# A change to a kernel

A Trainium2 kernel in raw Bass. Each change is traced through the code before it is run; then its result is given, and at the end why.

## The inputs

The reference program's inputs, by name, type and shape:

~~~text
x: float32 [32, 64, 512]
ctx_4096: float32 [32, 64, 512]
L0_xattn_wq: float32 [512, 4096]
L0_xattn_wk: float32 [512, 1024]
L0_xattn_wv: float32 [512, 1024]
L0_xattn_wo: float32 [4096, 512]
L0_ffn_W0: bfloat16 [1792, 512]
L0_ffn_bias0: bfloat16 [1792]
L0_ffn_W1: bfloat16 [512, 1792]
L0_ffn_bias1: bfloat16 [512]
L1_xattn_Wq: float32 [512, 512]
L1_xattn_Wk: float32 [512, 128]
L1_xattn_Wv: float32 [512, 128]
L1_xattn_Wo: float32 [512, 512]
L1_ffn_weight: float32 [512, 512]
L1_ffn_bias: float32 [512]
L1_ffn_centroids: float32 [64, 512]
L1_ffn_assignments: int32 [512]
~~~

## The kernel

This version passes the check below. Parts that the changes do not touch are left out, as marked.

~~~python
import math
import concourse.bass as bass
from concourse import mybir
from contextlib import ExitStack
F32 = mybir.dt.float32
F16 = mybir.dt.float16
BF16 = mybir.dt.bfloat16
U32 = mybir.dt.uint32
I32 = mybir.dt.int32
ALU = mybir.AluOpType
ACT = mybir.ActivationFunctionType
AX = mybir.AxisListType
P = 128
BATCH, SEQ, DIM = 32, 64, 512
TOKENS = BATCH * SEQ
TILES = TOKENS // P
KC = DIM // P
BLOCK = 512
BLOCKS = TOKENS // BLOCK
BT = BLOCK // P
# ... lines 21 to 24 left out
INNER = 1792
IC = INNER // P
NQ = 448
CLUSTERS = 64
THRESHOLD, TEMPERATURE = 0.01, 0.1
EPS = 1e-5
FP8_MAX, AMAX_MIN = 448.0, 1e-4
# ... lines 32 to 84 stand in the diff
    with stack:
        def sb(where, name, shape, dt):
            return where.enter_context(nc.sbuf_tensor(name, shape, dt))
        def pb(where, name, shape=(P, 512)):
            return where.enter_context(nc.psum_tensor(name, list(shape), F32))
        def sem(where, name):
            return where.enter_context(nc.semaphore(name))
        X = sb(stack, "X", [P, TILES, DIM], F32)
        ident = sb(stack, "ident", [P, P], F32)
        CT = sb(stack, "CT", [P, 2, KC, TOKENS], F16)
        rstd = sb(stack, "rstd", [P, TILES], F32)
        nmr = sb(stack, "nmr", [P, TILES], F32)
        bn = sb(stack, "bn", [P, TILES, 6], F32)
        mv = sb(stack, "mv", [P, TILES, 2], F32)
        var_eps, root, guess, work = (sb(stack, n, [P, TILES], F32) for n in ("var_eps", "root", "guess", "ln_work"))
        stat, var_ready, root_ready, ln_step, stats_ready = (
            sem(stack, n) for n in ("stat", "var_ready", "root_ready", "ln_step", "stats_ready"))
        LN_STEPS = 6
        PARTS = {0: BLOCKS, 1: BLOCKS, 2: BLOCKS, 3: TILES // 2}
# ... lines 104 to 108 left out
        def ln_moments(dve, use, part):
            per, s, at = ln_part(use, part)
            for i in range(per):
                dve.bn_stats(bn[:, i, :], X[:, part * per + i, :]).then_inc(stat, 1)
            if not (isinstance(at, int) and at == 0):
                dve.wait_ge(stats_ready, at)
            for i in range(per):
                dve.wait_ge(stat, part * per + (use * TILES + i + 1))
# ... lines 117 to 119 left out
            dve.tensor_scalar(var_eps[:, s], mv[:, 0:per, 1], EPS, None, ALU.add).then_inc(var_ready, 1)
# ... lines 121 to 142 left out
                act.wait_ge(var_ready, at + 1)
                act.activation(root[:, s], var_eps[:, s], ACT.Sqrt).then_inc(root_ready, 1)
        ln = (ln_stats_vector, ln_stats_scalar, stats_ready, parts_before)
        w0t_scope = stack.enter_context(ExitStack())
        ffn0_scope = stack.enter_context(ExitStack())
# ... lines 148 to 154 stand in the diff
            dve.wait_ge(stats_ready, parts_before(1) + part + 1)
            for i in range(part * BT, (part + 1) * BT):
                dve.tensor_scalar(XB[:, i, :, :].rearrange("p c t -> p (c t)"), X[:, i, :], rstd[:, i:i + 1], nmr[:, i:i + 1],
                                  ALU.mult, ALU.add).then_inc(xb_done, 1)
        def amax_x(dve, part):
            for i in range(part * BT, (part + 1) * BT):
                dve.wait_ge(xb_done, i + 1)
                last = dve.tensor_reduce(xa[:, i, :], XB[:, i, :, :], AX.X, ALU.max, apply_absolute_value=True)
            last.then_inc(xa_done, 1)
# ... lines 164 to 182 stand in the diff
            pool.wait_ge(x_sems["xq_done"], 1)
            pool.tensor_tensor(QX, VX, xs[:, 0, :].unsqueeze(2).to_broadcast([P, KC, P]), ALU.mult).then_inc(x_sems["xqs_done"], 1)
        first_x = (first_x_scalar, first_x_vector, first_x_pool)
        ahead_of_ffn0 = (W0T, XB, w0_ld, x_pieces, lambda act, part: ln_stats_scalar(act, 1, (part,)))
        NQH = REP * HEAD0
# ... lines 188 to 194 left out
        xt_scope = stack.enter_context(ExitStack())
        SQ, at = piece(bits16(W0T), 0, (KC, NQH), F32)
        SKV, at = piece(bits16(W0T), at, (KC, 2, HEAD0), F32)
        SO, at = piece(bits16(W0T), at, (REP, DIM), F32)
        WS1, at = piece(bits16(W0T), at, (2, 2, DIM), F16)
# ... lines 200 to 202 left out
        weight_sems0 = {n: sem(stack, "a0_" + n) for n in "sq_ld skv_ld so_ld qkv_hi qkv_lo".split()}
# ... lines 204 to 210 left out
        def high_q(act, g):
            act.wait_ge(W["sq_ld"], g * 16 + 16)
            act.activation(WQ[:, 0, :, :], SQ[:, :, :], ACT.Copy, scale=WEIGHT_SCALE).then_inc(W["qkv_hi"], 1)
# ... lines 214 to 224 left out
        SQ1, at = piece(bits16(W0T), 0, (KC, DIM), F32)
        SKV1, at = piece(bits16(W0T), at, (KC, 2, P), F32)
        SO1, at = piece(bits16(W0T), at, (REP, DIM), F32)
        ld1 = {n: sem(stack, "n1_" + n) for n in "sq_ld skv_ld so_ld".split()}
        SW, at = piece(bits16(W0T), 0, (4, DIM), F32)
        SC, at = piece(bits16(W0T), at, (DIM,), F32)
        BI, at = piece(bits16(W0T), at, (DIM,), F32)
        AS, at = piece(bits16(W0T), at, (DIM,), I32)
# ... lines 233 to 246 left out
        XT = sb(xt_scope, "XT", [P, 2, KC, TOKENS], F16)
        w0t = nc.dram_tensor("w0t", [P, 2 * KC * INNER], F16, kind="Internal").ap()
        w1t = nc.dram_tensor("w1t", [P, 2 * IC * DIM], F16, kind="Internal").ap()
        with ExitStack() as ph:
            CS = sb(ph, "CS", [P, TILES, DIM], F32)
            XN = sb(ph, "XN", [P, 2, DIM], F32)
# ... lines 253 to 274 left out
            def _(pool):
                pool.memset(ident[:, :], 0.0).then_inc(ident_ready, 1)
                pool.wait_ge(ident_ready, 1)
                pool.affine_select(out=ident[:, :], in_=ident[:, :], compare_op=ALU.not_equal, fill=1.0,
                                   base=0, pattern=[[-1, P]], channel_multiplier=1).then_inc(ident_ready, 1)
# ... lines 280 to 286 left out
            def _(pe):
                pe.wait_ge(ident_ready, 2)
                for n, (x_too, i) in enumerate(UNITS):
                    if not x_too:
                        if i % BT == 0:
                            pe.wait_ge(c_ld[i // BT], 16)
                        src = CS[:, i, :]
                    else:
                        pe.wait_ge(xn_ready, i + 1)
                        src = XN[:, i % 2, :]
# ... lines 297 to 307 left out
            def _(act):
                for n in range(2 * TILES):
# ... lines 310 to 312 left out
                    act.activation(dst(n, 0), bank(n), ACT.Copy).then_inc(hi_done, 1)
# ... lines 314 to 316 left out
            def _(dve):
                for n in range(2 * TILES):
                    if n % (2 * BT) == 0:
                        ln_stats_vector(dve, 0, (n // (2 * BT),), x_ld)
                    dve.wait_ge(hi_done, n + 1)
                    dve.tensor_tensor(dst(n, 1), bank(n), dst(n, 0), ALU.subtract).then_inc(lo_done, 1)
                low_q(dve, 0)
                low_kv(dve, 0)
# ... lines 325 to 331 stand in the diff
        ffn1(nc, sb, pb, sem, X, ident, rstd, nmr, (ln_moments, ln_scales) + ln[1:], (SW, SC, BI, AS), ld2, out)
def attention0(nc, sb, pb, sem, X, ident, XT, CT, w0, w1, w0t_dram, w1t_dram, ahead_of_ffn0,
               weights, weight_sems, loads, splits, piece, bits16, VW, first_x):
    exp_scale = float(HEAD0) ** -0.5
    with ExitStack() as ph:
        W0T, XB, w0_ld, x_pieces, stats_x = ahead_of_ffn0
# ... lines 338 to 340 left out
        WO = sb(ph, "WO", [P, 2, REP, DIM], F16)
        QT = sb(ph, "QT", [P, 2, BB, REP, SEQ], F16)
        KT = sb(ph, "KT", [P, 2, BB, SEQ], F16)
        V = sb(ph, "V", [P, 2, BT, 2, HEAD0], F16)
        E = sb(ph, "E", [P, 2, BB, SEQ], F32)
        ST = sb(ph, "ST", [P, 3, 2, BB], F32)
        PT = sb(ph, "PT", [P, 2, BT, REP * SEQ], F16)
        OT = sb(ph, "OT", [P, 2, REP, BLOCK], F16)
        words = bits16(XB)
# ... lines 350 to 356 stand in the diff
        tv = [pb(ph, f"tv{i}") for i in range(2)]
# ... lines 358 to 364 stand in the diff
        PREP = ((1, 0, 8), (2, 8, 16))
        def prepared(t, last):
            return [] if last else [(n, lo, hi) for n, (at, lo, hi) in enumerate(PREP) if at == t]
        def n_of(g, t, per, c):
            return g * (SPG * per) + (t * per + c)
        @block.sync
        def _(sp):
            with sp.Fori(0, GROUPS - 1) as g:
                sp.dma_start(WB[:, 0:8, :].rearrange("p (t c) k -> p t (c k)", t=2),
                             w0[bass.ds(g * 256, 256), :].rearrange("(t p) k -> p t k", p=P)).then_inc(S["wb_ld"], 16)
                sp.dma_start(WB[:, 8:16, :].rearrange("p (t c) k -> p t (c k)", t=4),
                             w1[:, bass.ds(g * 256, 256)].rearrange("(t p) k -> p t k", p=P)).then_inc(S["wb_ld"], 16)
                sp.wait_ge(S["qkv_lo"], g * 2 + 2)
                load_qkv(sp, g + 1)
                sp.wait_ge(S["wt_lo"], g * 4 + 4)
                sp.dma_start(w0t_dram.rearrange("p (s c n) -> p s c n", s=2, c=KC)[:, :, :, bass.ds(g * 256, 256)],
                             WS0[:, :, :, :]).then_inc(S["w_st"], 16)
                sp.dma_start(w1t_dram.rearrange("p (s c n) -> p s c n", s=2, c=IC)[:, :, bass.ds(g * 2, 2), :],
                             WS1[:, :, :, :]).then_inc(S["w_st"], 16)
                sp.wait_ge(S["w_st"], g * 32 + 32)
# ... lines 385 to 390 left out
        def _(pool):
            pool.memset(V[:, :, :, :, :], 0.0).then_inc(S["zeroed"], 1)
            with pool.Fori(0, GROUPS - 1) as g:
                for n, (t, lo, hi) in enumerate(PREP):
                    v = VW[:, n, 0:hi - lo, :]
                    pool.wait_ge(S["wsum"], g * 2 + (n + 1))
                    pool.tensor_tensor(v, v, MW[:, 0:hi - lo, :], ALU.subtract).then_inc(S["wq_done"], 1)
                    pool.wait_ge(S["wq_done"], g * 2 + (n + 1))
                    pool.tensor_tensor(v, v, ws[:, lo:hi].unsqueeze(2).to_broadcast([P, hi - lo, P]), ALU.mult).then_inc(S["wqs_done"], 1)
            first_x[2](pool)
        @block.tensor
        def _(pe):
            def project(g, t, units):
                for u in units:
# ... lines 405 to 410 left out
                    if u < 5:
                        for n, (k, (a, b)) in enumerate([(k, ab) for ab in PASSES for k in range(KC)]):
                            w = WQ[:, a, k, u * HEAD0:(u + 1) * HEAD0] if u < 4 else WKV[:, a, k, 0, :]
                            src = XT if u < 4 else CT
# ... lines 415 to 469 left out
            def group(g, last):
                for t in range(SPG):
                    nxt = (g, t + 1) if t < SPG - 1 else (g + 1, 0)
# ... lines 473 to 477 left out
                    split = prepared(t - 1, last)
# ... lines 479 to 485 left out
                    for n, lo, hi in split:
                        pe.wait_ge(S["wt_lo"], g * 4 + hi // 4)
# ... lines 488 to 502 left out
        def w_bank(u, lo):
            return xp[u - lo // 4][:, :].rearrange("p (c n) -> p c n", c=4 if u < 2 else 2)
        def w_out(part, u):
            return WS0[:, part, :, u * P:(u + 1) * P] if u < 2 else WS1[:, part, :, (u - 2) * 256:(u - 1) * 256]
        @block.scalar
        def _(act):
# ... lines 509 to 515 stand in the diff
                    act.wait_ge(S["wt_done"], g * 4 + (u + 1))
                    act.activation(w_out(0, u), w_bank(u, lo), ACT.Copy, scale=WEIGHT_SCALE).then_inc(S["wt_hi"], 1)
            def high(g, t, units):
                for u in units:
                    act.wait_ge(S["pj_done"], n_of(g, t, 6, u + 1))
                    if u < 4:
                        act.activation(QT[:, 0, :, u, :], q_bank(u), ACT.Copy, scale=UNSCALE).then_inc(S["pj_hi"], 1)
                    elif u == 4:
                        act.activation(KT[:, 0, :, :], q_bank(u), ACT.Copy, scale=UNSCALE).then_inc(S["pj_hi"], 1)
                    else:
                        act.activation(V[0:64, 0, :, 0, :], v_bank(0), ACT.Copy, scale=UNSCALE)
                        act.activation(V[64:128, 0, :, 1, :], v_bank(1), ACT.Copy, scale=UNSCALE).then_inc(S["pj_hi"], 1)
            def group(g, last):
                for t in range(SPG):
                    nxt = (g, t + 1) if t < SPG - 1 else (g + 1, 0)
                    more = not (last and t == SPG - 1)
                    for jp in range(2):
                        act.wait_ge(S["sub_done"], n_of(g, t, 2, jp + 1))
                        act.activation(E[:, jp, :, :], E[:, jp, :, :], ACT.Exp, scale=exp_scale).then_inc(S["exp_done"], 1)
# ... lines 535 to 542 left out
                    for i in range(2):
                        act.wait_ge(S["tp_done"], n_of(g, t, 2, i + 1))
                        act.activation(PT[:, 0, 2 * i:2 * i + 2, :], tv[i][:, :].rearrange("p (i n) -> p i n", i=2),
                                       ACT.Copy).then_inc(S["tp_hi"], 1)
# ... lines 547 to 550 left out
                    if t == 0:
                        act.wait_ge(S["so_ld"], g * 16 + 16)
                        act.wait_ge(S["xp_done"], g * (SPG * 4) + 1)
                        act.activation(WO[:, 0, :, :], SO[:, :, :], ACT.Copy, scale=WEIGHT_SCALE).then_inc(S["o_hi"], 1)
                    if more:
                        high(*nxt, (4,))
                    for i in range(BT):
                        act.wait_ge(S["pv_done"], n_of(g, t, 4, i + 1))
                        act.activation(o_out(0, i), o_bank(i), ACT.Copy).then_inc(S["ot_hi"], 1)
# ... lines 560 to 572 left out
        def _(dve):
            def low(g, t, u):
                dve.wait_ge(S["pj_hi"], n_of(g, t, 6, u + 1))
                if u < 5:
                    to = (QT[:, 1, :, u, :], QT[:, 0, :, u, :]) if u < 4 else (KT[:, 1, :, :], KT[:, 0, :, :])
                    dve.scalar_tensor_tensor(out=to[0], in0=q_bank(u), scalar=UNSCALE, in1=to[1],
                                             op0=ALU.mult, op1=ALU.subtract).then_inc(S["pj_lo"], 1)
                else:
                    for h in range(2):
                        rows = slice(h * 64, (h + 1) * 64)
                        last = dve.scalar_tensor_tensor(out=V[rows, 1, :, h, :], in0=v_bank(h), scalar=UNSCALE,
                                                        in1=V[rows, 0, :, h, :], op0=ALU.mult, op1=ALU.subtract)
                    last.then_inc(S["pj_lo"], 1)
            def scale_weights(g):
# ... lines 587 to 603 stand in the diff
                    dve.scalar_tensor_tensor(out=w_out(1, u), in0=w_bank(u, lo), scalar=WEIGHT_SCALE, in1=w_out(0, u),
                                             op0=ALU.mult, op1=ALU.subtract).then_inc(S["wt_lo"], 1)
            def scores_less_max(g, t, jp):
                s3 = sc[jp][:, :].rearrange("p (b k) -> p b k", b=BB)
                dve.wait_ge(S["sc_done"], n_of(g, t, 2, jp + 1))
                dve.reduce_max(ST[:, 0, jp, :], s3, AX.X).then_inc(S["max_done"], 1)
                dve.wait_ge(S["max_done"], n_of(g, t, 2, jp + 1))
                dve.tensor_tensor(E[:, jp, :, :], s3, ST[:, 0, jp, :].unsqueeze(2).to_broadcast([P, BB, SEQ]),
                                  ALU.subtract).then_inc(S["sub_done"], 1)
            def normalise(g, t, jp):
                at = n_of(g, t, 2, jp + 1)
                dve.wait_ge(S["exp_done"], at)
                dve.reduce_sum(ST[:, 1, jp, :], E[:, jp, :, :], AX.X).then_inc(S["sum_done"], 1)
# ... lines 617 to 619 left out
                dve.tensor_tensor(E[:, jp, :, :], E[:, jp, :, :], ST[:, 2, jp, :].unsqueeze(2).to_broadcast([P, BB, SEQ]),
                                  ALU.mult).then_inc(S["p_done"], 1)
            def group(g, last):
                for t in range(SPG):
                    nxt = (g, t + 1) if t < SPG - 1 else (g + 1, 0)
# ... lines 625 to 636 left out
                    if more:
                        low(*nxt, 2)
                    x_ahead(0)
                    if more:
                        low(*nxt, 3)
                    x_ahead(1)
                    for i in range(2):
                        dve.wait_ge(S["tp_hi"], n_of(g, t, 2, i + 1))
                        dve.tensor_tensor(PT[:, 1, 2 * i:2 * i + 2, :], tv[i][:, :].rearrange("p (i n) -> p i n", i=2),
                                          PT[:, 0, 2 * i:2 * i + 2, :], ALU.subtract).then_inc(S["tp_lo"], 1)
                    for p in prepared(t - 1, last):
                        low_weights(g, *p)
                    if more:
                        low(*nxt, 4)
                    x_ahead(2)
                    for i in range(BT):
                        dve.wait_ge(S["ot_hi"], n_of(g, t, 4, i + 1))
                        dve.tensor_tensor(o_out(1, i), o_bank(i), o_out(0, i), ALU.subtract).then_inc(S["ot_lo"], 1)
                    if t == 0:
                        dve.wait_ge(S["o_hi"], g + 1)
                        dve.scalar_tensor_tensor(out=WO[:, 1, :, :], in0=SO[:, :, :], scalar=WEIGHT_SCALE, in1=WO[:, 0, :, :],
# ... lines 658 to 665 stand in the diff
                    for p in prepared(t, last):
                        weights_to_grid(g, *p)
                    for i in range(BT):
                        if t == 0 and i == 2 and not last:
                            scale_weights(g)
                        dve.wait_ge(S["xp_done"], n_of(g, t, 4, i + 2))
                        xt = X[:, t * BT + i, :]
                        dve.scalar_tensor_tensor(out=xt, in0=xp[i % 2][:, :], scalar=UNSCALE, in1=xt,
                                                 op0=ALU.mult, op1=ALU.add).then_inc(S["x_acc"], 1)
# ... lines 675 to 682 left out
            with dve.Fori(0, GROUPS - 1) as g:
                group(g, False)
            group(GROUPS - 1, True)
def ffn0(nc, sb, pb, sem, X, ident, ahead_of_ffn0, x_scales, x_buffers, x_sems, w1t_dram, b0, b1,
# ... lines 687 to 707 stand in the diff
        et = [pb(ph, f"et{i}") for i in range(2)]
# ... lines 709 to 721 stand in the diff
        def fixed(tile):
            return 2 * tile[0] + tile[1] if isinstance(tile[0], int) else None
        def live(tile):
            return fixed(tile) is None or 0 <= fixed(tile) < TILES
        def nr(tile):
            return 2 * tile[0] + tile[1]
        def count(tile, per, c):
            return tile[0] * (2 * per) + (tile[1] * per + c)
        def steps(engine, step):
            for i in range(-1, 6):
                step((0, i))
            with engine.Fori(3, TILES // 2 - 1) as p:
                step((p, 0))
                step((p, 1))
            for i in range(TILES - 2, TILES + 3):
                step((0, i))
        @block.sync
        def _(sp):
            sp.dma_start(B0[:, :], b0.partition_broadcast(1)).then_inc(S["b_ld"], 16)
            sp.dma_start(B1[:, :], b1.partition_broadcast(1)).then_inc(S["b_ld"], 16)
            sp.dma_start(W1T[:, :, :, :], w1t_dram.rearrange("p (s c n) -> p s c n", s=2, c=IC)).then_inc(S["w1_ld"], 16)
            sp.wait_ge(S["d_done"], 4 * TILES)
            load_weights1(sp)
        @block.tensor
        def _(pe):
            def first_product(i, qs):
                for q in qs:
                    if q == 0:
                        pe.wait_ge(S["xt_lo"], count(i, 1, 1))
                    if live(ahead(i, -1)):
                        pe.wait_ge(S["gelu_done"], count(i, 4, q - 3))
                    pe.matmul(db[q][:, 0:NQ], ones[:, :], B0S[:, q * NQ:(q + 1) * NQ], start=True, stop=False)
                    for n, (k, (a, b)) in enumerate([(k, ab) for ab in PASSES for k in range(KC)]):
                        last = pe.matmul(db[q][:, 0:NQ], XD[:, i[1] % 2, a, k, :], W0T[:, b, k, q * NQ:(q + 1) * NQ],
                                         start=False, stop=n == 3 * KC - 1)
                    last.then_inc(S["d_done"], 1)
            def transpose_x(i):
                pe.wait_ge(S["xqs_done"], count(i, 1, 1))
                for k in range(KC):
# ... lines 761 to 772 stand in the diff
                    pe.wait_ge(S["eb_done"], count(i, 1, 0))
                pe.matmul(eb[:, :], ones[:, :], B1S[:, :], start=True, stop=False)
                for n in range(4):
                    pe.wait_ge(S["et_lo"], count(i, 4, n + 1))
                    for c in range(*GROUP_OF[n]):
# ... lines 778 to 785 stand in the diff
                if live(old):
                    transpose_hidden(old, 0)
# ... lines 788 to 799 stand in the diff
                    first_product(i, (3,))
                if live(old):
                    if fixed(i) == 2:
                        pe.wait_ge(S["w1_ld"], 16)
                    second_product(old)
            steps(pe, step)
        def et_bank(n):
            a, b = GROUP_OF[n]
            return et[n % 2][:, 0:(b - a) * P].rearrange("p (c t) -> p c t", c=b - a)
        @block.scalar
        def _(act):
            def x_times_rec(i):
                if live(ahead(i, -1)):
                    act.wait_ge(S["xqs_done"], count(i, 1, 0))
# ... lines 814 to 829 stand in the diff
                    act.activation(DB[:, i[1] % 2, :, :].rearrange("p c t -> p (c t)")[:, q * NQ:(q + 1) * NQ],
                                   db[q][:, 0:NQ], ACT.Gelu, scale=UNSCALE).then_inc(S["gelu_done"], 1)
            def out_e(i):
                act.wait_ge(S["e_done"], count(i, 1, 1))
                act.activation(EB[:, i[1] % 2, :], eb[:, :], ACT.Copy, scale=UNSCALE).then_inc(S["eb_done"], 1)
            def high_x(i):
                act.wait_ge(S["xt_done"], count(i, 1, 1))
                act.activation(XD[:, i[1] % 2, 0, :, :], xt[:, :].rearrange("p (k t) -> p k t", k=KC), ACT.Copy).then_inc(S["xt_hi"], 1)
            def high_e(i, ns):
                for n in ns:
                    a, b = GROUP_OF[n]
                    act.wait_ge(S["et_done"], count(i, 4, n + 1))
                    act.activation(DT[:, 0, a:b, :], et_bank(n), ACT.Copy).then_inc(S["et_hi"], 1)
            def step(i):
                older, old, hidden, nxt, after = (ahead(i, by) for by in (-3, -2, -1, 1, 2))
                if live(older):
# ... lines 846 to 865 stand in the diff
                    stats_x(act, 3)
                if fixed(i) in LN_STEPS:
                    stats_scalar(act, 2, LN_STEPS[fixed(i)])
            steps(act, step)
# ... lines 870 to 896 stand in the diff
                                  ALU.subtract).then_inc(S["xt_lo"], 1)
            def low_e(i, ns):
                for n in ns:
                    a, b = GROUP_OF[n]
                    dve.wait_ge(S["et_hi"], count(i, 4, n + 1))
                    dve.tensor_tensor(DT[:, 1, a:b, :], et_bank(n), DT[:, 0, a:b, :], ALU.subtract).then_inc(S["et_lo"], 1)
            def step(i):
                old, hidden, nxt, after = (ahead(i, by) for by in (-2, -1, 1, 2))
# ... lines 905 to 922 stand in the diff
                        piece(dve, 2)
                    if fixed(i) == X3_STEPS[n]:
                        piece(dve, 3)
                for part in LN_STEPS.get(fixed(i), ()):
# ... lines 927 to 934 stand in the diff
            def quant_x(i):
                V, M = VX[:, :, :], MX[:, :, :]
                pool.wait_ge(S["xsum"], count(i, 1, 1))
                pool.tensor_tensor(V, V, M, ALU.subtract).then_inc(S["xq_done"], 1)
                if live(ahead(i, -1)):
                    pool.wait_ge(S["xt_lo"], count(i, 1, 0))
# ... lines 941 to 968 stand in the diff
    HALF = TILES // 2
    with ExitStack() as ph:
        QT = sb(ph, "QT1", [P, 2, BATCH, REP, SEQ], F16)
        KT = sb(ph, "KT1", [P, 2, TOKENS], F16)
        V = sb(ph, "V1", [P, 2, TILES, P], F16)
        WO = sb(ph, "WO1", [P, 2, REP, DIM], F16)
        mask = sb(ph, "mask", [P, GROUPS], F16)
        KM = sb(ph, "KM", [P, 2, 2, GROUPS, 2, SEQ], F16)
        km_done = sem(ph, "km_done")
        def block_keys(pool, r, t):
            for s in range(2):
                pool.tensor_tensor(KM[:, r, s, :, :, :].rearrange("p g b k -> p g (b k)"),
                                   KT[:, s, bass.ds(t * P, P)].unsqueeze(1).to_broadcast([P, GROUPS, P]),
                                   mask[:, :].unsqueeze(2).to_broadcast([P, GROUPS, P]), ALU.mult).then_inc(km_done, 1)
        with ExitStack() as part:
            WQ = sb(part, "WQ1", [P, 2, KC, REP, GROUPS, HEAD1], F16)
            WKV = sb(part, "WKV1", [P, 2, KC, 2, P], F16)
            XT = sb(part, "XT1", [P, 2, KC, TOKENS], F16)
            SQ, SKV, SO = staged
            XN = sb(part, "XN1", [P, 2, DIM], F32)
# ... lines 989 to 991 left out
            S = {n: sem(part, "n1_" + n) for n in names.split()} | loaded
# ... lines 993 to 995 left out
            def _(pool):
                pool.memset(mask[:, :], 1.0).then_inc(S["mask_done"], 1)
                for n, (step, base, cm) in enumerate(((-HEAD1, 0, 1), (HEAD1, HEAD1 - 1, -1))):
                    pool.wait_ge(S["mask_done"], n + 1)
                    pool.affine_select(out=mask[:, :], in_=mask[:, :], compare_op=ALU.is_ge, fill=0.0, base=base,
                                       pattern=[[step, GROUPS]], channel_multiplier=cm).then_inc(S["mask_done"], 1)
# ... lines 1002 to 1123 left out
        with ExitStack() as part:
# ... lines 1125 to 1140 left out
            def first(p, r):
# ... lines 1142 to 1248 left out
            def _(act):
                def place_values(p, r, t):
                    if not (isinstance(p, int) and p == 0):
                        act.wait_ge(S["ot_done"], n_of(p - 1, r, 1, 1))
                    for b in range(2):
                        for h in range(2):
                            src = V[b * 64:(b + 1) * 64, :, t, :].rearrange("p s (q h d) -> p s q h d", q=4, h=2)[:, :, :, h, :]
# ... lines 1256 to 1347 left out
def ffn1(nc, sb, pb, sem, X, ident, rstd, nmr, ln, staged, loaded, out):
# ... lines 1349 to 1351 left out
    with ExitStack() as ph:
# ... lines 1353 to 1358 left out
        ones = sb(ph, "ones", [P, P], F16)
        XN = sb(ph, "XN2", [P, 2, DIM], F32)
        XT = sb(ph, "XT2", [P, 2, 2, KC, P], F16)
# ... lines 1362 to 1376 left out
        S = {n: sem(ph, "f1_" + n) for n in names.split()} | loaded
# ... lines 1378 to 1390 left out
        def live(p):
            return not isinstance(p, int) or p < HALF
# ... lines 1393 to 1417 left out
                    pool.tensor_tensor(X[:, i, :], X[:, i, :], OM[:, i % OMS, :], ALU.add).then_inc(S["x_done"], 1)
# ... lines 1419 to 1469 left out
        def _(act):
# ... lines 1471 to 1486 left out
            def step(p):
# ... lines 1488 to 1500 left out
        def _(dve):
# ... lines 1502 to 1537 left out
            def step(p):
# ... lines 1539 to 1601 left out
~~~

## The check

Each version is built for the chip and then run in the instruction-level simulator with its race detector on. The run must end, and the outputs must be finite and agree with the reference within bounds. A version can fail by a data race, a semaphore race, a deadlock, NaN or inf, wrong values, a read of memory that it has not written, or a refusal by the build. The simulator fills memory that was never written with NaN and refuses most reads of bytes that still belong to an earlier tile.

## Change 1, to the kernel above

~~~diff
--- before.py
+++ after.py
@@ -32,53 +32,50 @@
 WEIGHT_SCALE = 64.0
 UNSCALE = 1.0 / WEIGHT_SCALE
 PASSES = ((0, 0), (0, 1), (1, 0))
-SCALE_STEPS = 16
+SCALE_STEPS = 15
 SUBNORMAL = 1.5 * 2.0 ** -6
 TO_GRID = 2.0 ** 20
-def quant_scales(dve, amax, scale, rec_hi, rec_lo, tmp, step, base):
+HALF_ULP = FP8_MAX * 2.0 ** -24
+BELOW, ABOVE = -HALF_ULP / 1.75, HALF_ULP / 1.3125
+NUDGE, WIDE = 2.0 ** -18, 12.0
+def quant_scales(dve, amax, scale, rec, tmp, step, base):
     u = lambda a: a.bitcast(U32)
-    clamped, top, rest, rem, s_hi = (tmp[:, i] for i in range(5))
+    clamped, first, top, rest, rem = (tmp[:, i] for i in range(5))
+    ts, tt = dve.tensor_scalar, dve.tensor_tensor
     stt = lambda o, a, c, b, op0, op1: dve.scalar_tensor_tensor(out=o, in0=a, scalar=c, in1=b, op0=op0, op1=op1)
     ops = (
-        lambda: dve.tensor_scalar(clamped, amax, AMAX_MIN, None, ALU.max),
-        lambda: dve.tensor_scalar(scale, clamped, 1.0 / FP8_MAX, None, ALU.mult),
-        lambda: dve.tensor_scalar(u(top), u(scale), 0xFFFFF000, None, ALU.bitwise_and),
-        lambda: dve.tensor_tensor(rest, scale, top, ALU.subtract),
+        lambda: ts(clamped, amax, AMAX_MIN, None, ALU.max),
+        lambda: ts(first, clamped, 1.0 / FP8_MAX, None, ALU.mult),
+        lambda: ts(u(top), u(first), 0xFFFFF000, None, ALU.bitwise_and),
+        lambda: tt(rest, first, top, ALU.subtract),
         lambda: stt(rem, top, -FP8_MAX, clamped, ALU.mult, ALU.add),
         lambda: stt(rem, rest, -FP8_MAX, rem, ALU.mult, ALU.add),
-        lambda: stt(scale, rem, 1.0 / FP8_MAX, scale, ALU.mult, ALU.add),
+        lambda: stt(scale, rem, 1.0 / FP8_MAX, first, ALU.mult, ALU.add),
+        lambda: tt(top, scale, first, ALU.subtract),
         lambda: dve.reciprocal(rest, scale),
-        lambda: dve.tensor_scalar(u(rec_hi), u(rest), 0xFFFFFF00, None, ALU.bitwise_and),
-        lambda: dve.tensor_scalar(u(s_hi), u(scale), 0xFFFF0000, None, ALU.bitwise_and),
-        lambda: dve.tensor_tensor(top, s_hi, rec_hi, ALU.mult),
-        lambda: dve.tensor_tensor(s_hi, scale, s_hi, ALU.subtract),
-        lambda: dve.tensor_scalar(top, top, -1.0, 1.0, ALU.mult, ALU.add),
-        lambda: dve.tensor_tensor(s_hi, s_hi, rec_hi, ALU.mult),
-        lambda: dve.tensor_tensor(top, top, s_hi, ALU.subtract),
-        lambda: dve.tensor_tensor(rec_lo, top, rest, ALU.mult),
+        lambda: stt(rem, top, -FP8_MAX, rem, ALU.mult, ALU.add),
+        lambda: tt(rem, rem, rest, ALU.mult),
+        lambda: ts(top, rem, ABOVE, WIDE, ALU.is_gt, ALU.mult),
+        lambda: stt(top, rem, BELOW, top, ALU.is_lt, ALU.subtract),
+        lambda: ts(top, top, -NUDGE, 1.0 + NUDGE / 2, ALU.mult, ALU.add),
+        lambda: tt(rec, rest, top, ALU.mult),
     )
     assert len(ops) == SCALE_STEPS
     for n, op in enumerate(ops):
         if n:
             dve.wait_ge(step, base + n)
         op().then_inc(step, 1)
-def round_to_grid(dve, V, M, sems, at):
-    bits, m_done, done = sems
+def to_grid(dve, V, M, sems, at):
+    w_done, cut, bits, m_done, done = sems
+    dve.wait_ge(w_done, at)
+    dve.tensor_scalar(V.bitcast(U32), V.bitcast(U32), 0xFFFFFF00, None, ALU.bitwise_and).then_inc(cut, 1)
+    dve.wait_ge(cut, at)
     dve.tensor_scalar(M.bitcast(U32), V.bitcast(U32), 0x7F800000, 0x00400000,
                       ALU.bitwise_and, ALU.bitwise_or).then_inc(bits, 1)
     dve.wait_ge(bits, at)
     dve.tensor_scalar(M, M, SUBNORMAL, TO_GRID, ALU.max, ALU.mult).then_inc(m_done, 1)
     dve.wait_ge(m_done, at)
     dve.tensor_tensor(V, V, M, ALU.add).then_inc(done, 1)
-def to_grid(dve, V, M, src, rec_lo, chunks, sems, at):
-    w_done, v_done = sems[:2]
-    dve.wait_ge(w_done, at)
-    for c in range(chunks):
-        last = dve.scalar_tensor_tensor(out=V[:, c, :], in0=src[:, c, :], scalar=rec_lo(c), in1=V[:, c, :],
-                                        op0=ALU.mult, op1=ALU.add)
-    last.then_inc(v_done, 1)
-    dve.wait_ge(v_done, at)
-    round_to_grid(dve, V, M, sems[2:], at)
 def fused_decoder_kernel(nc, x, ctx, wq0, wk0, wv0, wo0, w0, b0, w1, b1,
                          wq1, wk1, wv1, wo1, weight, bias, centroids, assignments, out):
     stack = ExitStack()
@@ -148,7 +145,7 @@
         W0T = sb(w0t_scope, "W0T", [P, 2, KC, INNER], F16)
         XB = sb(ffn0_scope, "XB", [P, TILES, KC, P], BF16)
         xa = sb(ffn0_scope, "xamax", [P, TILES, KC], F32)
-        xs, xh, xl = (sb(ffn0_scope, "x" + n, [P, TILES, KC], F32) for n in ("scale", "rec_hi", "rec_lo"))
+        xs, xr = (sb(ffn0_scope, "x" + n, [P, TILES, KC], F32) for n in ("scale", "rec"))
         xtmp = sb(ffn0_scope, "xtmp", [P, 5, BT, KC], F32)
         xb_done, xa_done, xstep, w0_ld = (sem(stack, n) for n in ("xb_done", "xa_done", "xstep", "w0_ld"))
         def norm_x(dve, part):
@@ -164,19 +161,18 @@
         def scales_x(dve, part):
             dve.wait_ge(xa_done, part + 1)
             s = slice(part * BT, (part + 1) * BT)
-            quant_scales(dve, xa[:, s, :], xs[:, s, :], xh[:, s, :], xl[:, s, :], xtmp, xstep, part * SCALE_STEPS)
+            quant_scales(dve, xa[:, s, :], xs[:, s, :], xr[:, s, :], xtmp, xstep, part * SCALE_STEPS)
         x_pieces = (lambda dve, part: ln_moments(dve, 1, part), lambda dve, part: ln_scales(dve, 1, part), norm_x, amax_x, scales_x)
         VW = sb(ffn0_scope, "VW", [P, 2, 8, P], F32)
         VX, MX, QX = VW[:, 0, 0:KC, :], VW[:, 0, KC:2 * KC, :], VW[:, 1, 0:KC, :]
-        x_sems = {n: sem(stack, "f0_" + n) for n in "xw_done xv_done xbits xm_done xsum xq_done xqs_done".split()}
+        x_sems = {n: sem(stack, "f0_" + n) for n in "xw_done xcut xbits xm_done xsum xq_done xqs_done".split()}
         def first_x_scalar(act):
             act.wait_ge(xstep, SCALE_STEPS)
             for k in range(KC):
-                last = act.activation(VX[:, k, :], XB[:, 0, k, :], ACT.Copy, scale=xh[:, 0, k:k + 1])
+                last = act.activation(VX[:, k, :], XB[:, 0, k, :], ACT.Copy, scale=xr[:, 0, k:k + 1])
             last.then_inc(x_sems["xw_done"], 1)
         def first_x_vector(dve):
-            to_grid(dve, VX, MX, XB[:, 0, :, :], lambda c: xl[:, 0, c:c + 1], KC,
-                    [x_sems[n] for n in ("xw_done", "xv_done", "xbits", "xm_done", "xsum")], 1)
+            to_grid(dve, VX, MX, [x_sems[n] for n in ("xw_done", "xcut", "xbits", "xm_done", "xsum")], 1)
         def first_x_pool(pool):
             pool.wait_ge(x_sems["xsum"], 1)
             pool.tensor_tensor(VX, VX, MX, ALU.subtract).then_inc(x_sems["xq_done"], 1)
@@ -325,7 +321,7 @@
         attention0(nc, sb, pb, sem, X, ident, XT, CT, w0, w1, w0t, w1t, ahead_of_ffn0,
                    weights0, weight_sems0, (load_qkv, load_o), (high_q, high_kv, low_q, low_kv), piece, bits16, VW, first_x)
         xt_scope.close()
-        ffn0(nc, sb, pb, sem, X, ident, ahead_of_ffn0, (xs, xh, xl, xstep), (VX, MX, QX), x_sems, w1t, b0, b1,
+        ffn0(nc, sb, pb, sem, X, ident, ahead_of_ffn0, (xs, xr, xstep), (VX, MX, QX), x_sems, w1t, b0, b1,
              load_weights1, ln[:2])
         ffn0_scope.close()
         attention1(nc, sb, pb, sem, X, ident, CT, rstd, nmr, ln, (SQ1, SKV1, SO1), ld1, load_weights2)
@@ -350,7 +346,7 @@
         WB, at = piece(words, 0, (16, P), BF16)
         MW, at = piece(words, at, (8, P), F32)
         WS0, at = piece(words, at, (2, KC, 2 * P), F16)
-        wa, ws, wh, wl = (sb(ph, "w" + n, [P, 16], F32) for n in ("amax", "scale", "rec_hi", "rec_lo"))
+        wa, ws, wr = (sb(ph, "w" + n, [P, 16], F32) for n in ("amax", "scale", "rec"))
         wtmp = sb(ph, "wtmp", [P, 5, 16], F32)
         sc = [pb(ph, f"sc{i}") for i in range(2)]
         pj = [pb(ph, f"pj{i}") for i in range(2)]
@@ -358,7 +354,7 @@
         xp = [pb(ph, f"xp{i}") for i in range(2)]
         names = ("zeroed o_hi o_lo sc_done pj_done tp_done pv_done xp_done "
                  "exp_done pj_hi tp_hi ot_hi max_done sub_done sum_done rcp_done p_done pj_lo tp_lo ot_lo x_acc "
-                 "wb_ld wa_done wstep ww_done wv_done wbits wm_done wsum wqs_done wq_done wt_done wt_hi wt_lo w_st")
+                 "wb_ld wa_done wstep ww_done wcut wbits wm_done wsum wqs_done wq_done wt_done wt_hi wt_lo w_st")
         S = {n: sem(ph, "a0_" + n) for n in names.split()} | weight_sems
         block = ph.enter_context(nc.Block())
         SPG = BLOCKS
@@ -509,7 +505,7 @@
             def weights_times_rec(g, n, lo, hi):
                 act.wait_ge(S["wstep"], g * SCALE_STEPS + SCALE_STEPS)
                 for c in range(lo, hi):
-                    last = act.activation(VW[:, n, c - lo, :], WB[:, c, :], ACT.Copy, scale=wh[:, c:c + 1])
+                    last = act.activation(VW[:, n, c - lo, :], WB[:, c, :], ACT.Copy, scale=wr[:, c:c + 1])
                 last.then_inc(S["ww_done"], 1)
             def high_weights(g, n, lo, hi):
                 for u in range(lo // 4, hi // 4):
@@ -587,17 +583,10 @@
                 dve.wait_ge(S["wb_ld"], g * 32 + 32)
                 dve.tensor_reduce(wa[:, :], WB[:, :, :], AX.X, ALU.max, apply_absolute_value=True).then_inc(S["wa_done"], 1)
                 dve.wait_ge(S["wa_done"], g + 1)
-                quant_scales(dve, wa[:, :], ws[:, :], wh[:, :], wl[:, :], wtmp, S["wstep"], g * SCALE_STEPS)
-            def weights_add_rest(g, n, lo, hi):
-                dve.wait_ge(S["ww_done"], g * 2 + (n + 1))
-                for c in range(hi - lo):
-                    last = dve.scalar_tensor_tensor(out=VW[:, n, c, :], in0=WB[:, lo + c, :], scalar=wl[:, lo + c:lo + c + 1],
-                                                    in1=VW[:, n, c, :], op0=ALU.mult, op1=ALU.add)
-                last.then_inc(S["wv_done"], 1)
+                quant_scales(dve, wa[:, :], ws[:, :], wr[:, :], wtmp, S["wstep"], g * SCALE_STEPS)
             def weights_to_grid(g, n, lo, hi):
-                dve.wait_ge(S["wv_done"], g * 2 + (n + 1))
-                round_to_grid(dve, VW[:, n, 0:hi - lo, :], MW[:, 0:hi - lo, :],
-                              [S[x] for x in ("wbits", "wm_done", "wsum")], g * 2 + (n + 1))
+                to_grid(dve, VW[:, n, 0:hi - lo, :], MW[:, 0:hi - lo, :],
+                        [S[x] for x in ("ww_done", "wcut", "wbits", "wm_done", "wsum")], g * 2 + (n + 1))
             def low_weights(g, n, lo, hi):
                 for u in range(lo // 4, hi // 4):
                     dve.wait_ge(S["wt_hi"], g * 4 + (u + 1))
@@ -658,8 +647,6 @@
                                                  op0=ALU.mult, op1=ALU.subtract).then_inc(S["o_lo"], 1)
                     if t == SPG - 2 and not last:
                         low_q(dve, g + 1)
-                    for p in prepared(t, last):
-                        weights_add_rest(g, *p)
                     x_ahead(3)
                     if more:
                         low(*nxt, 5)
@@ -687,21 +674,20 @@
          load_weights1, ln_stats):
     with ExitStack() as ph:
         W0T, XB, w0_ld, x_pieces, stats_x = ahead_of_ffn0
-        xs, xh, xl, xstep = x_scales
+        xs, xr, xstep = x_scales
         stats_vector, stats_scalar = ln_stats
         W1T = sb(ph, "W1T", [P, 2, IC, DIM], F16)
         B0, B1 = sb(ph, "B0", [1, INNER], BF16), sb(ph, "B1", [1, DIM], BF16)
-        B0S, B1S = sb(ph, "B0S", [1, INNER], BF16), sb(ph, "B1S", [1, DIM], BF16)
-        ones = sb(ph, "ones0", [1, P], BF16)
+        B0S, B1S = sb(ph, "B0S", [P, INNER], BF16), sb(ph, "B1S", [P, DIM], BF16)
+        ones = sb(ph, "ones0", [P, P], BF16)
         VX, MX, QX = x_buffers
         XD = sb(ph, "XD", [P, 2, 2, KC, P], F16)
         DB = sb(ph, "DB", [P, 2, IC, P], BF16)
         da = sb(ph, "damax", [P, IC], F32)
-        ds_, dh, dl = (sb(ph, "d" + n, [P, 2, IC], F32) for n in ("scale", "rec_hi", "rec_lo"))
+        ds_, dr = (sb(ph, "d" + n, [P, 2, IC], F32) for n in ("scale", "rec"))
         dtmp = sb(ph, "dtmp", [P, 5, IC], F32)
         VD = sb(ph, "VD", [P, 2, IC, P], F32)
         MD = sb(ph, "MD", [P, IC, P], F32)
-        QD = sb(ph, "QD", [P, IC, P], F32)
         DT = sb(ph, "DT", [P, 2, IC, P], F16)
         EB = sb(ph, "EB", [P, 2, DIM], BF16)
         db = [pb(ph, f"db{i}") for i in range(4)]
@@ -709,13 +695,13 @@
         xt = pb(ph, "xt")
         eb = pb(ph, "eb")
         names = ("w1_ld b_ld "
-                 "xt_done xt_hi xt_lo d_done ones_done bias_ready gelu_done da_done dstep dw_done dv_done dbits dm_done dsum "
+                 "xt_done xt_hi xt_lo d_done ones_done bias_zeroed bias_ready gelu_done da_done dstep dw_done dcut dbits dm_done dsum "
                  "dq_done dqs_done et_done et_hi et_lo e_done eb_done x_done")
         S = {n: sem(ph, "f0_" + n) for n in names.split()} | x_sems
         block = ph.enter_context(nc.Block())
         X2_STEPS, X3_STEPS = (0, 0, 1, 1, 1), (2, 3, 3, 4, 5)
         LN_STEPS = {TILES: (0, 1), TILES + 1: (2,)}
-        THIRDS = [(0, 4), (4, 8), (8, 14)]
+        HALVES = [(0, 7), (7, 14)]
         GROUP_OF = [(0, 4), (4, 8), (8, 12), (12, 14)]
         def ahead(tile, by):
             return tile[0], tile[1] + by
@@ -761,12 +747,11 @@
                     last = pe.transpose(xt[:, k * P:(k + 1) * P], QX[:, k, :], ident[:, :])
                 last.then_inc(S["xt_done"], 1)
             def transpose_hidden(i, n):
-                if n < 3:
-                    pe.wait_ge(S["dqs_done"], count(i, 3, n + 1))
+                pe.wait_ge(S["dqs_done"], count(i, 4, n + 1))
                 if n >= 2 or live(ahead(i, -1)):
                     pe.wait_ge(S["et_lo"], count(i, 4, n - 1))
                 for c in range(*GROUP_OF[n]):
-                    last = pe.transpose(et[n % 2][:, (c % 4) * P:(c % 4 + 1) * P], QD[:, c, :], ident[:, :])
+                    last = pe.transpose(et[n % 2][:, (c % 4) * P:(c % 4 + 1) * P], VD[:, i[1] % 2, c, :], ident[:, :])
                 last.then_inc(S["et_done"], 1)
             def second_product(i):
                 if live(ahead(i, -1)):
@@ -778,8 +763,6 @@
                         for a, b in PASSES:
                             last = pe.matmul(eb[:, :], DT[:, a, c, :], W1T[:, b, c, :],
                                              start=False, stop=c == IC - 1 and (a, b) == PASSES[-1])
-                    if n == 0:
-                        transpose_hidden(i, 3)
                 last.then_inc(S["e_done"], 1)
             def step(i):
                 old, nxt = ahead(i, -2), ahead(i, 1)
@@ -788,12 +771,13 @@
                     transpose_hidden(old, 1)
                 if fixed(i) == 0:
                     pe.wait_ge(w0_ld, 16)
-                    pe.wait_ge(S["ones_done"], 1)
+                    pe.wait_ge(S["ones_done"], 2)
                     pe.wait_ge(S["bias_ready"], 2)
                 if live(i):
                     first_product(i, (0, 1, 2))
                 if live(old):
                     transpose_hidden(old, 2)
+                    transpose_hidden(old, 3)
                 if live(nxt):
                     transpose_x(nxt)
                 if live(i):
@@ -814,16 +798,25 @@
                 if fixed(i) in range(0, TILES, BT):
                     act.wait_ge(xstep, (fixed(i) // BT + 1) * SCALE_STEPS)
                 for k in range(KC):
-                    last = act.activation(VX[:, k, :], XB[:, nr(i), k, :], ACT.Copy, scale=xh[:, nr(i), k:k + 1])
+                    last = act.activation(VX[:, k, :], XB[:, nr(i), k, :], ACT.Copy, scale=xr[:, nr(i), k:k + 1])
                 last.then_inc(S["xw_done"], 1)
             def d_times_rec(i):
                 r = i[1] % 2
                 act.wait_ge(S["dstep"], count(i, SCALE_STEPS, SCALE_STEPS))
                 if live(ahead(i, -2)):
-                    act.wait_ge(S["dqs_done"], count(i, 3, -3))
+                    act.wait_ge(S["et_done"], count(i, 4, -4))
                 for c in range(IC):
-                    last = act.activation(VD[:, r, c, :], DB[:, r, c, :], ACT.Copy, scale=dh[:, r, c:c + 1])
+                    last = act.activation(VD[:, r, c, :], DB[:, r, c, :], ACT.Copy, scale=dr[:, r, c:c + 1])
                 last.then_inc(S["dw_done"], 1)
+            def d_times_scale(i, ns):
+                r = i[1] % 2
+                for n in ns:
+                    act.wait_ge(S["dq_done"], count(i, 2, n // 2 + 1))
+                    for c in range(*GROUP_OF[n]):
+                        if c == HALVES[1][0]:
+                            act.wait_ge(S["dq_done"], count(i, 2, 2))
+                        last = act.activation(VD[:, r, c, :], VD[:, r, c, :], ACT.Copy, scale=ds_[:, r, c:c + 1])
+                    last.then_inc(S["dqs_done"], 1)
             def gelu(i, qs):
                 for q in qs:
                     act.wait_ge(S["d_done"], count(i, 4, q + 1))
@@ -846,20 +839,24 @@
                     out_e(older)
                 if live(old):
                     high_e(old, (0, 1))
-                if live(hidden):
-                    d_times_rec(hidden)
                 if live(i):
                     gelu(i, (0, 1))
+                if live(hidden):
+                    d_times_scale(hidden, (0, 1))
+                if live(i):
+                    gelu(i, (2,))
                 if live(old):
-                    high_e(old, (2,))
+                    high_e(old, (2, 3))
                 if live(nxt):
                     high_x(nxt)
                 if live(after):
                     x_times_rec(after)
                 if live(i):
-                    gelu(i, (2, 3))
-                if live(old):
-                    high_e(old, (3,))
+                    gelu(i, (3,))
+                if live(hidden):
+                    d_times_scale(hidden, (2, 3))
+                if live(i):
+                    d_times_rec(i)
                 if fixed(i) == X2_STEPS[1]:
                     stats_x(act, 2)
                 if fixed(i) == X3_STEPS[1]:
@@ -870,27 +867,25 @@
         @block.vector
         def _(dve):
             def quant_x(i):
-                to_grid(dve, VX[:, :, :], MX[:, :, :], XB[:, nr(i), :, :], lambda c: xl[:, nr(i), c:c + 1], KC,
-                        [S[n] for n in ("xw_done", "xv_done", "xbits", "xm_done", "xsum")], count(i, 1, 1))
+                to_grid(dve, VX[:, :, :], MX[:, :, :],
+                        [S[n] for n in ("xw_done", "xcut", "xbits", "xm_done", "xsum")], count(i, 1, 1))
+            def amax_d(i, n):
+                r = i[1] % 2
+                a, b = HALVES[n]
+                dve.wait_ge(S["gelu_done"], count(i, 4, 2 * n + 2))
+                dve.tensor_reduce(da[:, a:b], DB[:, r, a:b, :], AX.X, ALU.max, apply_absolute_value=True).then_inc(S["da_done"], 1)
             def scales_d(i):
                 r = i[1] % 2
-                dve.wait_ge(S["gelu_done"], count(i, 4, 4))
-                dve.tensor_reduce(da[:, :], DB[:, r, :, :], AX.X, ALU.max, apply_absolute_value=True).then_inc(S["da_done"], 1)
-                dve.wait_ge(S["da_done"], count(i, 1, 1))
-                quant_scales(dve, da[:, :], ds_[:, r, :], dh[:, r, :], dl[:, r, :], dtmp, S["dstep"], count(i, SCALE_STEPS, 0))
-            def add_rest(i):
+                dve.wait_ge(S["da_done"], count(i, 2, 2))
+                quant_scales(dve, da[:, :], ds_[:, r, :], dr[:, r, :], dtmp, S["dstep"], count(i, SCALE_STEPS, 0))
+            def grid_d(i):
+                to_grid(dve, VD[:, i[1] % 2, :, :], MD[:, :, :],
+                        [S[n] for n in ("dw_done", "dcut", "dbits", "dm_done", "dsum")], count(i, 1, 1))
+            def off_grid_d(i):
                 r = i[1] % 2
-                dve.wait_ge(S["dw_done"], count(i, 1, 1))
-                for c in range(IC):
-                    last = dve.scalar_tensor_tensor(out=VD[:, r, c, :], in0=DB[:, r, c, :], scalar=dl[:, r, c:c + 1],
-                                                    in1=VD[:, r, c, :], op0=ALU.mult, op1=ALU.add)
-                last.then_inc(S["dv_done"], 1)
-            def grid_d(i):
-                V = VD[:, i[1] % 2, :, :]
-                if live(ahead(i, -1)):
-                    dve.wait_ge(S["dq_done"], count(i, 3, 0))
-                dve.wait_ge(S["dv_done"], count(i, 1, 1))
-                round_to_grid(dve, V, MD[:, :, :], [S[n] for n in ("dbits", "dm_done", "dsum")], count(i, 1, 1))
+                dve.wait_ge(S["dsum"], count(i, 1, 1))
+                for a, b in HALVES:
+                    dve.tensor_tensor(VD[:, r, a:b, :], VD[:, r, a:b, :], MD[:, a:b, :], ALU.subtract).then_inc(S["dq_done"], 1)
             def low_x(i):
                 dve.wait_ge(S["xt_hi"], count(i, 1, 1))
                 dve.tensor_tensor(XD[:, i[1] % 2, 1, :, :], xt[:, :].rearrange("p (k t) -> p k t", k=KC), XD[:, i[1] % 2, 0, :, :],
@@ -905,18 +900,18 @@
                 if live(old):
                     low_e(old, (0, 1))
                 if live(hidden):
-                    add_rest(hidden)
+                    grid_d(hidden)
+                    off_grid_d(hidden)
+                if live(i):
+                    amax_d(i, 0)
                 if live(old):
-                    low_e(old, (2,))
-                if live(hidden):
-                    grid_d(hidden)
+                    low_e(old, (2, 3))
                 if live(nxt):
                     low_x(nxt)
                 if live(after):
                     quant_x(after)
-                if live(old):
-                    low_e(old, (3,))
                 if live(i):
+                    amax_d(i, 1)
                     scales_d(i)
                 for n, piece in enumerate(x_pieces):
                     if fixed(i) == X2_STEPS[n]:
@@ -927,8 +922,9 @@
                     dve.wait_ge(S["x_done"], (part + 1) * BT)
                     stats_vector(dve, 2, (part,))
             dve.wait_ge(S["b_ld"], 32)
+            dve.wait_ge(S["bias_zeroed"], 2)
             for scaled, bias in ((B0S, B0), (B1S, B1)):
-                dve.tensor_scalar(scaled[:, :], bias[:, :], WEIGHT_SCALE, None, ALU.mult).then_inc(S["bias_ready"], 1)
+                dve.tensor_scalar(scaled[0:1, :], bias[:, :], WEIGHT_SCALE, None, ALU.mult).then_inc(S["bias_ready"], 1)
             steps(dve, step)
         @block.gpsimd
         def _(pool):
@@ -941,28 +937,20 @@
                 pool.wait_ge(S["xq_done"], count(i, 1, 1))
                 pool.tensor_tensor(QX[:, :, :], V, xs[:, nr(i), :].unsqueeze(2).to_broadcast([P, KC, P]),
                                    ALU.mult).then_inc(S["xqs_done"], 1)
-            def quant_d(i):
-                r = i[1] % 2
-                pool.wait_ge(S["dsum"], count(i, 1, 1))
-                for n, (a, b) in enumerate(THIRDS):
-                    pool.tensor_tensor(VD[:, r, a:b, :], VD[:, r, a:b, :], MD[:, a:b, :], ALU.subtract).then_inc(S["dq_done"], 1)
-                    if n == 0 and live(ahead(i, -1)):
-                        pool.wait_ge(S["et_done"], count(i, 4, 0))
-                    pool.wait_ge(S["dq_done"], count(i, 3, n + 1))
-                    pool.tensor_tensor(QD[:, a:b, :], VD[:, r, a:b, :],
-                                       ds_[:, r, a:b].unsqueeze(2).to_broadcast([P, b - a, P]), ALU.mult).then_inc(S["dqs_done"], 1)
             def add_x(i):
                 pool.wait_ge(S["eb_done"], count(i, 1, 1))
                 pool.tensor_tensor(X[:, nr(i), :], X[:, nr(i), :], EB[:, i[1] % 2, :], ALU.add).then_inc(S["x_done"], 1)
             def step(i):
-                older, hidden, nxt = (ahead(i, by) for by in (-3, -1, 1))
+                older, nxt = (ahead(i, by) for by in (-3, 1))
                 if live(nxt) and fixed(nxt) != 0:
                     quant_x(nxt)
                 if live(older):
                     add_x(older)
-                if live(hidden):
-                    quant_d(hidden)
-            pool.memset(ones[:, :], 1.0).then_inc(S["ones_done"], 1)
+            for zeros in (B0S, B1S):
+                pool.memset(zeros[:, :], 0.0).then_inc(S["bias_zeroed"], 1)
+            pool.memset(ones[:, :], 0.0).then_inc(S["ones_done"], 1)
+            pool.wait_ge(S["ones_done"], 1)
+            pool.memset(ones[0:1, :], 1.0).then_inc(S["ones_done"], 1)
             steps(pool, step)
 def attention1(nc, sb, pb, sem, X, ident, CT, rstd, nmr, ln, staged, loaded, load_weights2):
     exp_scale = float(HEAD1) ** -0.5
~~~

### Trace

1. Hunks in order.
- `SCALE_STEPS` goes from 16 to 15. `quant_scales` is rewritten with one reciprocal `rec`. `to_grid` gains a `cut` step and loses the `rec_lo` addition.
- `xh`/`xl` become `xr`, and `xv_done` becomes `xcut`.
- `wh`/`wl` become `wr`, `wv_done` becomes `wcut`, and `weights_add_rest` is removed.
- ffn0 buffers: `B0S`, `B1S` and `ones` grow to P rows. `dr` replaces `dh`/`dl`, and `QD` is removed.
- ffn0 PE: transposes read `VD`; group 3 moves ahead of `second_product`; `dqs_done` counts 4 per tile.
- ffn0 ACT: `d_times_scale` is added, and `d_times_rec` moves to the end of the step.
- ffn0 DVE: `amax_d` works in halves and `off_grid_d` is added.
- ffn0 Pool: `quant_d` is removed and zeroing memsets are added.

2. `quant_scales`. The list holds clamp, first, top, rest, rem, rem, scale, top, reciprocal, rem, rem, top, top, top, rec: 15, equal to `SCALE_STEPS`. Every operation after the first waits on `base + n`, so each temporary is written before its read. `tmp` still has five rows.
Numerically, `rem` ends as (clamped − 448·scale)/scale. The factor is 1 + N/2 normally, 1 − N/2 below and 1 + 12.5N above, with N = 2^-18. Cutting 8 bits leaves steps of at most 2^-15 relative. For bf16 inputs, near-ties lie about 1/(256·32) = 2^-13 away. The normal nudge truncates back onto the tie and the other two leave it on the intended side. No wrong value is visible.

3. x and weight paths. `xw_done` leads to `xcut`, `xbits`, `xm_done` and `xsum`, with count 1 for tile 0 and 2 for tile 1. For weights, can the second `weights_to_grid` overwrite `MW` while Pool reads it? At t=2 DVE first runs `low_weights` for `prepared(1)`, whose `wt_hi` follows the transposes behind `wqs_done`, and so Pool's subtraction. Closed. The removed `weights_add_rest` was only one more reader of `WB`.

4. Bias. Pool zeroes `B0S` and `B1S`, giving `bias_zeroed` 2. DVE waits for 2 and writes row 0. PE waits for `bias_ready` 2 and `ones_done` 2. The second `ones` memset waits for the first. All 128 rows are written before the matmul, and rows 1 to 127 contribute zeros.

5. `VD` slots. `d_times_rec(i)` waits `et_done` ≥ 4i−4, which is all four groups of tile i−2. Take tile 2: the wait is 4, so tile 0 has been transposed. `d_times_scale` waits `dq_done` 2i+1, and at c=7 waits 2i+2, matching `HALVES`. Transposes wait `dqs_done` 4i+n+1, and four increments per tile are made. `MD` is rewritten by `grid_d` after `dw_done`; ACT issued that tile's `d_times_rec` after waiting for the previous tile's `dq_done`. Closed.

6. `DB`, `da`, `ds_`. Half 0 needs gelu 0 and 1: 2·448 = 896 = 7·128 columns, correct. `ds_[r]` is rewritten after DVE waited for `et_hi` of tile i−2, which follows the transposes of its scaled values. `DB[r]` is rewritten after ACT waited for the `dq_done` of tile i−2 in step i−1, which follows `dw_done`. Closed.

7. Does the new order form a cycle? In step 5, ACT runs `high_e(3, (0, 1))`, gelu 0 and 1 of tile 5, then scales tile 4. DVE has by then only needed those `et_hi` increments and the previous step's `dw_done`, so `dq_done` arrives. PE groups 2 and 3 need `et_lo` 13 and 14 from `low_e(3, (0, 1))`. ACT's `x_times_rec(7)` needs Pool's `quant_x(6)`, whose `xsum` came from DVE step 4. `d_times_rec(5)` needs `scales_d(5)`, which needs only gelu 3 before it. No cycle.

8. Waits that went with `quant_d`. Pool's `add_x` reads `EB[:, i[1] % 2, :]`. ACT's `out_e` writes the same slot after only `act.wait_ge(S["e_done"], count(i, 1, 1))`. What holds `out_e(t)` behind `add_x(t-2)`?
In the old code, Pool step s ran `add_x(s-3)` and then `quant_d(s-1)`. Its `dqs_done` released PE transposes, and their `et_done` released ACT's `high_e` in step s+1. So `out_e` at step s+2 was behind that `add_x`. That chain is gone: `dqs_done` now comes from ACT.

9. Middle trip, step 10. `out_e(7)` must follow `add_x(5)`, in Pool step 8. Pool step 9 issues `quant_x(10)`, and ACT step 9's `x_times_rec(11)` waited on its `xqs_done`. The remaining chain passes through later Pool work. The Trainium skill's GPSIMD page says each core starts the next instruction after its own share of the preceding one, so the `xqs_done` of `quant_x(10)` also says that `add_x(5)` is done.

10. Tail, with 16 tiles. `quant_x(15)` runs in Pool step 14, ahead of `add_x(11)` in that step. Steps 15 to 18 hold only `add_x(12)` to `add_x(15)`.
- ACT step 16, `out_e(13)`, writes slot 1, which `add_x(11)` reads. The last Pool signal ACT can have received is from `quant_x(15)`, issued before `add_x(11)`.
- ACT step 17, `out_e(14)`, writes slot 0, read by `add_x(12)`.
- ACT step 18, `out_e(15)`, writes slot 1, read by `add_x(13)`.

11. Could another semaphore order them? `x_done` is waited on by DVE at step 16 up to 8 (tile 7) and at step 17 up to 12 (tile 11). The latter comes after `out_e(13)` and does not cover tiles 12 or 13. PE's `second_product` waits `eb_done`, an ACT increment that says that `EB` was written, not that Pool has read it. `e_done` comes from PE, which now waits on Pool only through `xqs_done`. `x_acc` belongs to another phase. Nothing closes it.

12. Other outcomes. The build meets no new illegal operand: Pool touches SBUF only, and the transposes stay fp32 into fp32. Space shrinks with `QD` gone. The semaphores remain single-engine counters.

13. The forecast is a data race on `EB` in the ffn0 tail: ACT's `out_e(13)` against Pool's read in `add_x(11)`, then the pairs 14/12 and 15/13. Even if Pool usually finishes early, no wait orders the pair, and a race detector looks at that ordering. Deadlock, values and space showed no competing fault.

Verdict before the run: it fails with a data race (chance of passing: 8 in 100).

### Result

The version failed with a data race.

~~~text
RaceCondition: Single-core race (core 0)
WRITE(EB) without proper synchronization with prior op READ(EB) which is Pool instruction #100, but this WRITE is only synchronized with Pool instructions through #99.
Prior Instruction I-7321 :  PL TensorTensor wait:S[f0_eb_done]>=12 out=[dt.float32@X_set+5632:[[8192, 128], [1, 512]]] in=[dt.float32@X_set+5632:[[8192, 128], [1, 512]], dt.bfloat16@EB_set+512:[[1024, 128], [1, 512]]] op=AluOpType.add  update:S[f0_x_done]++1
Current Instruction I-6210 : ACT Activation wait:S[f0_e_done]>=14 out=[dt.bfloat16@EB_set+512:[[1024, 128], [1, 512]]] in=[dt.float32@eb_set:[[512, 128], [1, 512]], 0, 0.015625, 0] func=ActivationFunctionType.Copy  update:S[f0_eb_done]++1
~~~

## Trying a fix

Steps 8 to 10 already found this fault. The `EB` READ is `add_x(11)`, which waits for `f0_eb_done` 12 and is Pool #100. The WRITE is `out_e(13)`, which waits only for `f0_e_done` 14. A repair must make `out_e(t)` wait for the `x_done` of tile t-2.

~~~diff
--- before.py
+++ after.py
@@ -825,4 +825,6 @@
             def out_e(i):
                 act.wait_ge(S["e_done"], count(i, 1, 1))
+                if live(ahead(i, -2)):
+                    act.wait_ge(S["x_done"], count(i, 1, -1))
                 act.activation(EB[:, i[1] % 2, :], eb[:, :], ACT.Copy, scale=UNSCALE).then_inc(S["eb_done"], 1)
             def high_x(i):
~~~

`x_done` t-1 means that `add_x(t-2)` has finished reading the slot; for tile 13 the count is 12, and tiles 14 and 15 are covered too. The new wait could form a cycle, but `add_x(t-2)` stands in Pool step t+1 and needs only DVE step t and an earlier `eb_done`, while `out_e(t)` stands in ACT step t+3. The rest of the risk is a fault behind the first one, in left-out lines or in the new rounding values. Chance of passing: 87 in 100.

The patched version passed the check.

The pass confirms that the `EB` pair was the fault, that no cycle forms and that nothing else fails the check; the patched version was not run on a chip. The wait cures the race and keeps every part of the change. ACT may no longer refill a slot ahead of Pool. Up to `out_e(12)` the chain through `xqs_done` already gave that order, so the wait could stand only before `out_e(13)`, `out_e(14)` and `out_e(15)`. The sentence above that a repair must make every `out_e(t)` wait is therefore too strong.

## Why change 1 failed

The overwrite of a slot must be ordered after its last reader has finished, here by a direct wait or by a chain of waits through other work; the message reports that no such order reaches Pool instruction #100. The Trainium skill's architecture page calls unsynchronised concurrent access to the same memory a real hazard. Before the change, `quant_d` supplied the order in the tail as well, by the chain that step 8 follows. A chip could otherwise add tile 13's values into tile 11 whenever Pool lags (not run).

The trace in hindsight. The forecast was right. Step 10 decided it, naming the reported pair.

False steps:
- Step 3, "was only one more reader of `WB`": `weights_add_rest` also wrote `VW` and incremented `wv_done`.
- Step 7, "needs only gelu 3 before it": DVE's step 5 also places `low_e(3, (2, 3))`, `low_x(6)` and `quant_x(7)` before `amax_d(5, 1)`.
- Step 11, "which now waits on Pool only through `xqs_done`": PE also waits for `ones_done` 2, a Pool increment, and for `bias_ready`, which stands behind `bias_zeroed`. These precede the loop and do not order the pair.

Step 3's transposes rest partly on left-out lines. The patched version settles the doubts about deadlock and values under the check.

To carry over. When a block of work moves from one engine to another, list every slot reuse that its old semaphore chain ordered by the way, and recheck each through the last loop steps, where other work on that engine has run out.
